# A change to a kernel

A Trainium2 kernel in raw Bass. Each change is traced through the code before it is run; then its result is given, and at the end why.

## The inputs

The reference program's inputs, by name, type and shape:

~~~text
x: float32 [16, 128, 256]
ctx_1024: float32 [16, 128, 256]
mask_BxS2_ff1: float32 [16, 128]
L0_xattn_Wq: float32 [256, 256]
L0_xattn_bq: float32 [256]
L0_xattn_Wk: float32 [256, 256]
L0_xattn_bk: float32 [256]
L0_xattn_Wv: float32 [256, 256]
L0_xattn_bv: float32 [256]
L0_xattn_Wo: float32 [256, 256]
L0_xattn_bo: float32 [256]
L0_ffn_Wr: float32 [256, 8]
L0_ffn_rb: float32 [8]
L0_ffn_W1: float32 [8, 256, 512]
L0_ffn_W2: float32 [8, 512, 256]
L0_ffn_W3: float32 [8, 256, 512]
L0_ffn_Ws1: float32 [256, 512]
L0_ffn_Ws2: float32 [512, 256]
L0_ffn_Ws3: float32 [256, 512]
L1_xattn_Wq: float32 [256, 256]
L1_xattn_bq: float32 [256]
L1_xattn_Wk: float32 [256, 256]
L1_xattn_bk: float32 [256]
L1_xattn_Wv: float32 [256, 256]
L1_xattn_bv: float32 [256]
L1_xattn_Wo: float32 [256, 256]
L1_xattn_bo: float32 [256]
L1_ffn_router_weight: float32 [16, 256]
L1_ffn_e_bias: float32 [16]
L1_ffn_gate_w: float32 [16, 128, 256]
L1_ffn_up_w: float32 [16, 128, 256]
L1_ffn_down_w: float32 [16, 256, 128]
L1_ffn_sh_gate_w: float32 [256, 256]
L1_ffn_sh_up_w: float32 [256, 256]
L1_ffn_sh_down_w: float32 [256, 256]
~~~

## The kernel

This version passes the check below. Parts that the changes do not touch are left out, as marked.

~~~python
from contextlib import ExitStack
import numpy as np
import concourse.bass as bass
from concourse import mybir
B, S, D = 16, 128, 256
HEADS, HD = 16, 16
P = 128
KT = D // P
BLK = 4
NBLK = B // BLK
TOK = B * S
N = BLK * S
GRP = 4
NG = HEADS // GRP
# ... lines 15 to 21 left out
TILE = 256
TILES = (TOK * TOP0 + E0 * (TILE - 1)) // TILE
XW = D + 2
SHARED = UNITS - 2
BIG = 3.3895313892515355e38
def program(nc, x, ctxT, maskrow, tab_in, ident_in, aw, ab, arow, rw, rrow, fw, sort_in, empty_in, sorted_x, summed, out):
# ... lines 28 to 33 left out
    with ctx:
        def sb(stack, name, shape, dt):
            return stack.enter_context(nc.sbuf_tensor(name, shape, dt))
        def sem(name):
            return ctx.enter_context(nc.semaphore(name))
        xres = sb(ctx, "xres", [P, B, D], F32)
# ... lines 40 to 51 left out
        zero_col = sb(ctx, "zero_col", [P, 1], F32)
        spare_col = sb(ctx, "spare_col", [P, 1], F32)
        rope_tab = sb(ctx, "rope_tab", [P, 2, 2, S], F32)
        empty_row = sb(ctx, "empty_row", [P, 2, XW], F32)
# ... lines 56 to 66 left out
        NE, TOPS = [E0, E1], [TOP0, TOP1]
# ... lines 68 to 80 left out
        ctx_raw = sb(at, "ctx_raw", [P, KT, N], F32)
        ctx_hi = sb(at, "ctx_hi", [P, KT, N], F32R)
        ctx_lo = sb(at, "ctx_lo", [P, KT, N], F32R)
# ... lines 84 to 123 left out
        xn_all = sb(ft, "xn_all", [P, B, XW], F32)
# ... lines 125 to 145 left out
        bank = [ctx.enter_context(nc.psum_tensor(f"bank{i}", [P, 512], F32)) for i in range(8)]
# ... lines 147 to 150 left out
        s_x = [sem(f"s_x{n}") for n in range(NBLK)]
# ... lines 152 to 154 left out
        s_vset = sem("s_vset")
# ... lines 156 to 161 left out
        AT = [stage_sems(["aw_in0", "aw_in1", "aw_in2", "aw_hi", "aw_lo", "aw_lov", "ctx_in", "ctx_hi", "ctx_lo",
                          "proj", "raw", "rope", "rot", "q0set", "q1set", "kk", "vps", "vset", "v",
                          "score", "max", "low3", "lowT", "lowset", "lowcopy", "turn", "exp", "pv", "ocopy", "oback", "rden", "o",
                          "oT", "ocopied", "wo", "xadd", "xbo"], l)
              for l in range(2)]
        FF = [stage_sems(["w_in0", "w_in1", "w_hi", "w_lo", "up", "act", "hid", "hhi", "hlo", "y", "acc",
                          "route"], l) for l in range(2)]
        RT = {n: sem(n) for n in ("rprod", "rT", "rturn", "rcopy", "rfun_in", "rfun")}
# ... lines 170 to 176 stand in the diff
            if n < 2:
                return ((0, 2), (6, 2))[m // 2][n] + k
            return slot_bank(m // 2, n, (X0, X1)[k])
# ... lines 180 to 187 left out
        K0, K1, Q0, Q1, V0, V1, X0, X1 = "k0", "k1", "q0", "q1", "v0", "v1", "x0", "x1"
        PLAN = [{0: ((1, K0), (1, K1)), 1: ((1, Q0), (1, Q1)), 2: ((1, V0), (1, V1)),
                 3: ((2, X0), (2, K0)), 4: ((2, X1), (2, K1)), 5: ((2, Q0), (2, Q1)), 6: ((2, V0), (2, V1)),
                 7: ((3, X0), (3, K0)), 8: ((3, X1), (3, K1)), 9: ((3, Q0), (3, Q1)), 10: ((3, V0),), 11: ((3, V1),)},
                {0: ((1, Q0), (1, V1)), 1: ((1, Q1),), 2: ((2, X0), (2, X1)),
                 3: ((2, K0),), 4: ((2, K1),), 5: ((2, Q0), (2, Q1)), 6: ((2, V0), (2, V1)),
                 7: ((3, K0), (3, X0)), 8: ((3, K1), (3, X1)), 9: ((3, Q0), (3, Q1)), 10: ((3, V0),), 11: ((3, V1),)}]
        AHEAD = [((0, K0), (0, K1), (0, Q0), (0, Q1)),
                 ((0, K0), (0, K1), (1, K0), (1, K1), (0, Q0), (0, Q1))]
        def items_of(l, b):
            return PLAN[l].get(b, ())
        UNIT_ORDER = [[p for p in AHEAD[l] + tuple(q for b in sorted(PLAN[l]) for q in PLAN[l][b])
                       if p[1] in (K0, K1, Q0, Q1)] for l in range(2)]
# ... lines 201 to 211 left out
        STEPS = 2 * NBLK
# ... lines 213 to 228 left out
        def _(sp):
            def load_x(n):
                sp.dma_start(xres[:, BLK * n:BLK * (n + 1), :],
                             x[BLK * n:BLK * (n + 1)].rearrange("b s d -> s b d")).then_inc(s_x[n], 16)
            sp.dma_start(ctx_raw[:], ctxT[:, :, 0:N]).then_inc(AT[0]["ctx_in"], 16)
# ... lines 234 to 240 left out
            sp.dma_start(bv_row[0][:], arow[0][0:1, :].to_broadcast([P, D])).then_inc(s_bv, 16)
            load_x(2)
            load_x(3)
            def later_constants():
                sp.dma_start(mask_col[:], maskrow.rearrange("o (b t) -> (o t) b", t=S),
                             allow_slow_non_contiguous=True).then_inc(s_in, 16)
                sp.dma_start(bo_row[0][:], arow[0][1:2, :].to_broadcast([P, D])).then_inc(s_in, 16)
                sp.dma_start(bias_col[1][:], ab[1]).then_inc(s_in, 16)
                sp.dma_start(bv_row[1][:], arow[1][0:1, :].to_broadcast([P, D])).then_inc(s_in, 16)
                sp.dma_start(bo_row[1][:], arow[1][1:2, :].to_broadcast([P, D])).then_inc(s_in, 16)
                for l in range(2):
                    sp.dma_start(route_w[l][:], rw[l]).then_inc(s_in, 16)
                    sp.dma_start(route_b[l][:], rrow[l].to_broadcast([P, NE[l]])).then_inc(s_in, 16)
            for l in range(2):
                a, f, J = AT[l], FF[l], JT[l]
                if l > 0:
                    sp.wait_ge(TS["w_lo"], 2 * TILES - 2)
                    sp.dma_start(ctx_raw[:], ctxT[:, :, 0:N]).then_inc(a["ctx_in"], 16)
                    sp.wait_ge(TS["ycopy"], TILES)
# ... lines 260 to 277 stand in the diff
                    sp.wait_ge(a["ctx_lo"], n + 1)
                    sp.dma_start(ctx_raw[:], ctxT[:, :, n * N + N:n * N + 2 * N]).then_inc(a["ctx_in"], 16)
                if l == 0:
                    sp.dma_start(empty_row[:], empty_in).then_inc(TS["const_in"], 16)
                    sp.wait_ge(TS["const_in"], 16)
                    for c in range(2):
# ... lines 284 to 291 stand in the diff
                for par in range(2):
                    sp.dma_start(w_raw[:, par, 0:768 * J], fw[l][par + (0 if l else SHARED), :, :]).then_inc(f[f"w_in{par}"], 16)
                if l == 0:
# ... lines 295 to 298 left out
                    def tile_x(it, q):
# ... lines 300 to 304 left out
                        rows = sorted_x[ds(j * TILE, TILE), :] if not isinstance(it, int) else \
                            sorted_x[j * TILE:(j + 1) * TILE, :]
                        sp.dma_start(xs[:, q], rows.rearrange("(c p) d -> p c d", p=P)).then_inc(TS[f"x_in{q}"], 16)
# ... lines 308 to 314 stand in the diff
                        tile_x(pair + 1, 1)
                    if TILES % 2:
                        tile_x(PAIRS, 0)
                    continue
                with sp.Fori(1, HALF) as it:
                    for par in range(2):
                        sp.wait_ge(f["w_lo"], it * 2 + par - 1)
                        src = fw[l][ds(it * 2 + par, 1), :, :].rearrange("u p c -> p (u c)")
                        sp.dma_start(w_raw[:, par, 0:768 * J], src).then_inc(f[f"w_in{par}"], 16)
            for n in range(NBLK):
                sp.wait_ge(FF[1]["acc"], ((UNITS - 1) * NBLK + n + 1) * BLK)
                sp.dma_start(out[BLK * n:BLK * (n + 1)].rearrange("b s d -> s b d"),
                             xres[:, BLK * n:BLK * (n + 1), :]).then_inc(s_store, 16)
            sp.wait_ge(s_store, 16 * NBLK)
        @block.gpsimd
        def _(pool):
            def add_bias(m, n, bo, a):
                pool.wait_ge(LN["ln_xn"], 4 * (NBLK * m + n) + 4)
                rows = xres[:, BLK * n:BLK * (n + 1), :]
                nc.gpsimd.tensor_tensor(rows, rows, bo[:].unsqueeze(1).to_broadcast([P, BLK, D]),
                                        ALU.add).then_inc(a["xbo"], 1)
# ... lines 336 to 347 left out
            def context_low(a, m):
                pool.wait_ge(a["ctx_hi"], m + 1)
                nc.gpsimd.tensor_tensor(ctx_lo[:], ctx_raw[:], ctx_hi[:].bitcast(F32),
                                        ALU.subtract).then_inc(a["ctx_lo"], 1)
            def sorting():
# ... lines 353 to 365 left out
                nc.gpsimd.tensor_copy(xn_all[:, :, D], sort_c[:, NSORT:NSORT + B]).then_inc(TS["tlabel"], 1)
                for r in range(2):
# ... lines 368 to 372 left out
                    nc.gpsimd.tensor_copy(xn_all[:, :, D + 1], place_w[:, r, :]).then_inc(TS["tlabel"], 1)
                    pool.wait_ge(TS["tlabel"], r + 2)
                    for b in range(B):
                        nc.gpsimd.indirect_dma_start(
                            out=sorted_x, out_offset=bass.IndirectOffsetOnAxis(ap=place[:, r, b:b + 1], axis=0),
                            in_=xn_all[:, b, :], in_offset=None,
                            bounds_check=TILES * TILE - 1, oob_is_err=True).then_inc(TS["scatter"], 16)
# ... lines 380 to 383 left out
                    pool.wait_ge(TS[f"x_in{j % 2}"], 16 * (j // 2 + 1))
                    nc.gpsimd.tensor_copy(tile_w[:, j, :], xs[:, j % 2, :, D + 1]).then_inc(TS["tlabel"], 1)
                    nc.gpsimd.tensor_copy(tile_to[:, j, :], number).then_inc(TS["tlabel"], 1)
# ... lines 387 to 392 stand in the diff
                        nc.gpsimd.indirect_dma_start(
                            out=summed, out_offset=bass.IndirectOffsetOnAxis(ap=tile_to[:, j, c:c + 1], axis=0),
                            in_=y_sb[:, j % 2, c, :], in_offset=None, bounds_check=TOK + TILE, oob_is_err=True,
                            compute_op=ALU.add).then_inc(TS[f"y_out{j % 2}"], 16)
# ... lines 397 to 405 left out
            nc.gpsimd.memset(zero_col[:], 0.0).then_inc(s_set, 1)
# ... lines 407 to 413 left out
            for l in range(2):
# ... lines 415 to 425 left out
                def three_parts(b):
                    pool.wait_ge(a["max"], NG * (b + 1))
                    if b >= 2:
                        pool.wait_ge(a["lowT"], b - 1)
                    parts = low_col[:, b % 2, :].rearrange("p (r c) -> p r c", r=NG)
# ... lines 431 to 445 left out
                if l == 0:
                    rotate(0, K0)
                    pool.wait_ge(a["aw_hi"], 3)
                    nc.gpsimd.tensor_tensor(aw_lo[:, V_W].rearrange("p k d -> p (k d)"), aw_raw[:, 0, :],
                                            aw_hi[:, V_W].rearrange("p k d -> p (k d)").bitcast(F32),
# ... lines 451 to 458 stand in the diff
                    if l == 0:
                        for m, item in items_of(l, b - 1):
                            if item == Q1:
                                rotate(m, item)
                    if b in ((2, 6), (0, 6))[l]:
                        context_low(a, 2 + b // 4)
# ... lines 465 to 468 left out
                    if l == 0:
                        for m, item in items_of(l, b):
                            if item in (K0, K1, Q0):
# ... lines 472 to 489 left out
        def _(act):
            def deviation(m, n):
                act.wait_ge(LN["ln_var"], 4 * (NBLK * m + n) + 4)
                nc.scalar.activation(std[:, n, :], meanvar[:, n, :, 1], ACT.Sqrt,
# ... lines 494 to 499 stand in the diff
                    dst = xn_all[:, BLK * n + t, 0:D] if m % 2 else xn[:, n % 2, t, :]
                    nc.scalar.activation(dst, xres[:, BLK * n + t, :], ACT.Identity, bias=shift[:, n, t:t + 1],
                                         scale=rstd[:, n, t:t + 1]).then_inc(LN["ln_xn"], 1)
            def high(m, n, halves=range(KT)):
                for k in halves:
                    act.wait_ge(LN["ln_T"], 2 * (NBLK * m + n) + k + 1)
                    nc.scalar.activation(xT_hi[:, k, N * n:N * (n + 1)], bank[ln_bank(m, n, k)][:],
                                         ACT.Copy).then_inc(LN["ln_hi"], 1)
            def router_copy(l, n):
                rows = slice(0, 2 * NE[l])
# ... lines 510 to 512 left out
                nc.scalar.activation(router_rows(l, n), bank[router_bank(n)][rows, :],
                                     ACT.Copy).then_inc(RT["rT"], 1)
            def tile_weights_high(it, s):
                act.wait_ge(TS[f"w_in{s}"], it * 16 + 16)
                if s == 2 and isinstance(it, int) and it == 0:
                    act.wait_ge(FF[0]["y"], STEPS * 2)
# ... lines 519 to 572 left out
            for l in range(2):
# ... lines 574 to 579 left out
                def context_high(m):
                    act.wait_ge(a["ctx_in"], m * 16 + 16)
                    if m:
                        act.wait_ge(a["vps"], 2 * m)
                    nc.scalar.activation(ctx_hi[:], ctx_raw[:], ACT.Copy).then_inc(a["ctx_hi"], 1)
                def unit_out(m, item):
# ... lines 586 to 596 left out
                    src = bank[unit_bank(l, m, item)][:]
# ... lines 598 to 600 left out
                    else:
                        for h in range(2):
                            nc.scalar.activation(q_half[:, m % 2, 1, h, :], src, ACT.Identity, bias=q_bias[:, h:h + 1],
# ... lines 604 to 611 left out
                def low_copy(b):
                    act.wait_ge(a["lowT"], b + 1)
                    nc.scalar.activation(low_row[:, b % 2, :], bank[low_bank(l, b)][:, 0:P], ACT.Copy).then_inc(a["lowcopy"], 1)
                def exponential(b, r):
                    act.wait_ge(a["turn"], b + 1)
                    nc.scalar.activation(prob[:, b % 2, r, :], bank[4 + r][:], ACT.Exp,
                                         bias=mask_col[:, b:b + 1] if l else zero_col[:]).then_inc(a["exp"], 1)
                def output_copy(b):
                    act.wait_ge(a["pv"], b + 1)
                    nc.scalar.activation(o_turned[:, b % 2, :], bank[0][:], ACT.Copy).then_inc(a["ocopy"], 1)
                def output_turned_copy(b):
                    act.wait_ge(a["oT"], b + 1)
# ... lines 624 to 630 stand in the diff
                        if b in (14, 15):
                            normal(2 * l + 1, b - 14)
                        exponential(b, 0)
# ... lines 634 to 638 left out
                        if l == 0 and (b // BLK + 1, Q0) in items_of(l, b - 1):
                            unit_out(b // BLK + 1, Q0)
                        exponential(b, 2)
                        exponential(b, 3)
                        for m, item in items_of(l, b):
                            if l == 1 and item in (K0, K1, Q0, Q1):
                                unit_out(m, item)
                            elif item in (X0, X1):
                                high(2 * l, m, [(X0, X1).index(item)])
                            elif item in (K0, K1, Q0, Q1):
# ... lines 649 to 651 left out
                        if l == 0 and (b // BLK + 1, Q1) in items_of(l, b - 1):
                            unit_out(b // BLK + 1, Q1)
                        if b in ((2, 6), (0, 6))[l]:
                            context_high(2 + b // 4)
                        if l == 0 and b == 0:
                            deviation(0, 2)
                            deviation(0, 3)
                        if b == 12:
                            deviation(2 * l + 1, 0)
                            deviation(2 * l + 1, 1)
                    deviation(2 * l + 1, 2)
                    output_copy(B - 1)
                    output_turned_copy(B - 2)
                    high(2 * l + 1, 0)
                    output_turned_copy(B - 1)
                    normal(2 * l + 1, 2)
                    high(2 * l + 1, 1)
                if l == 0:
# ... lines 670 to 672 left out
                    deviation(0, 0)
                    normal(0, 0)
                    weights_high([1])
                    high(0, 0)
                    weights_high([2])
                    for item in (Q0, Q1):
                        unit_out(0, item)
# ... lines 680 to 686 stand in the diff
                    for item in (K0, K1):
                        unit_out(0, item)
                    context_high(1)
# ... lines 690 to 706 stand in the diff
                router_copy(l, 1)
                deviation(2 * l + 1, NBLK - 1)
                normal(2 * l + 1, NBLK - 1)
# ... lines 710 to 715 left out
                def router_function():
                    act.wait_ge(RT["rfun_in"], l + 1)
                    nc.scalar.activation(rt[1][:, :, 0:E], rt[1][:, :, 0:E],
                                         ACT.Exp if l == 0 else ACT.Sigmoid).then_inc(RT["rfun"], 1)
                def between(ls, j):
# ... lines 721 to 725 left out
                    if l == 0 and ls >= STEPS - 2 and j == 0:
                        tile_weights_high(0, ls - (STEPS - 2))
# ... lines 728 to 763 left out
        def _(dve):
            def statistics(m, n):
                for t in range(BLK):
                    nc.vector.bn_stats(stats[:, n % 2, t, :], xres[:, BLK * n + t, :]).then_inc(LN["ln_stat"], 1)
                for t in range(BLK):
                    dve.wait_ge(LN["ln_stat"], 4 * (NBLK * m + n) + t + 1)
                    nc.vector.bn_aggr(meanvar[:, n, t, :], stats[:, n % 2, t, :]).then_inc(LN["ln_var"], 1)
            def scales(m, n):
                dve.wait_ge(LN["ln_std"], (NBLK * m + n) + 1)
                nc.vector.reciprocal(rstd[:, n, :], std[:, n, :]).then_inc(LN["ln_rstd"], 1)
                dve.wait_ge(LN["ln_rstd"], 2 * (NBLK * m + n) + 1)
                nc.vector.scalar_tensor_tensor(out=shift[:, n, :], in0=meanvar[:, n, :, 0], scalar=-1.0,
                                               in1=rstd[:, n, :], op0=ALU.mult, op1=ALU.mult).then_inc(LN["ln_rstd"], 1)
            def low(m, n, halves=range(KT)):
                for k in halves:
                    dve.wait_ge(LN["ln_hi"], 2 * (NBLK * m + n) + k + 1)
                    cols = slice(N * n, N * (n + 1))
                    nc.vector.tensor_tensor(xT_lo[:, k, cols], bank[ln_bank(m, n, k)][:],
                                            xT_hi[:, k, cols].bitcast(F32), ALU.subtract).then_inc(LN["ln_lo"], 1)
            def route(l, f):
# ... lines 784 to 802 left out
                else:
                    V.tensor_tensor(a1, prods[:, :, 1, :], lg, ALU.add).then_inc(RT["rfun_in"], 1)
# ... lines 805 to 865 left out
                if l == 0:
                    for r in range(2):
# ... lines 868 to 870 left out
                        if r == 0:
                            V.tensor_reduce(place_w[:, r], hit[:], AX.X, ALU.add).then_inc(TS["idx"], 1)
# ... lines 873 to 898 left out
            def tiles_experts(V, link):
# ... lines 900 to 902 left out
                link(V.tensor_tensor(cmp_t[:], end.unsqueeze(1).to_broadcast([P, TILES, E]),
                                     tile_c.unsqueeze(2).to_broadcast([P, TILES, E]), ALU.is_le))
                link(V.tensor_reduce(of_tile[:], cmp_t[:], AX.X, ALU.add))
                link(V.tensor_scalar(of_tile[:], of_tile[:], float(E - 1), float(2 * P), ALU.min, ALU.mult))
                link(V.tensor_scalar(w_row[:, 0], of_tile[:], lane, None, ALU.add))
                link(V.tensor_scalar(w_row[:, 1], w_row[:, 0], float(P), None, ALU.add))
# ... lines 909 to 917 left out
            def tile_step(it, s, ahead, more):
# ... lines 919 to 923 left out
                dve.wait_ge(TS["hhi"], it * 4 + (s + 1))
                nc.vector.tensor_tensor(hid_lo[:, s % 2, 0, :], hid[:, s % 2, :],
                                        hid_hi[:, s % 2, 0, :].bitcast(F32),
# ... lines 927 to 937 stand in the diff
                    dve.wait_ge(f["y"], step_no(it, ls) * 2 + (sub // 2 + 1))
                    if not (first and ls < NBLK):
                        dve.wait_ge(f["acc"], (step_no(it, ls) - NBLK) * 4 + (sub + 1))
                    rows = xres[:, BLK * n + sub, :]
                    nc.vector.scalar_tensor_tensor(
                        out=rows, in0=bank[4 + 2 * (ls % 2) + sub // 2][:, D * (sub % 2):D * (sub % 2 + 1)],
                        scalar=gate[:, ds(it * 2 + par, 1), BLK * n + sub] if not isinstance(it, int)
                        else gate[:, it * 2 + par, BLK * n + sub:BLK * n + sub + 1],
                        in1=rows, op0=ALU.mult, op1=ALU.add).then_inc(f["acc"], 1)
# ... lines 947 to 954 left out
            def experts(f, J, it, first, between=None, begin=0):
                for ls in range(begin, STEPS):
# ... lines 957 to 966 left out
            def first_constants():
                dve.wait_ge(s_in, 16 * 9)
                dve.wait_ge(s_mask, 16)
                nc.vector.tensor_scalar(mask_b[:], mask_f[:], 1.0, -BIG, ALU.not_equal, ALU.mult).then_inc(s_vset, 1)
                nc.vector.tensor_scalar(mask_col[:], mask_col[:], 1.0, -BIG, ALU.not_equal, ALU.mult).then_inc(s_vset, 1)
                nc.vector.tensor_scalar(q_bias[:], quarter_col[:], bias_col[1][:, 3:4], None, ALU.mult).then_inc(s_vset, 1)
            def picks():
                dve.wait_ge(s_ident, 16)
                nc.vector.tensor_reduce(half_col[:], ident[:].rearrange("p (r j d) -> p j r d", r=NG, j=2), AX.XY,
                                        ALU.add).then_inc(s_cols, 1)
                strips = ident[:].rearrange("p (r c) -> p r c", r=NG)
                nc.vector.tensor_reduce(pick_col[:], strips[:, :, 0:3 * GRP].rearrange("p r (k h) -> p h r k", k=3), AX.XY,
                                        ALU.add).then_inc(s_cols, 1)
                nc.vector.tensor_reduce(first_col[:], strips[:, :, 0], AX.X, ALU.add).then_inc(s_cols, 1)
                dve.wait_ge(s_cols, 3)
                nc.vector.tensor_scalar(quarter_col[:], half_col[:], 0.25, None, ALU.mult).then_inc(s_cols, 1)
                nc.vector.tensor_copy(first_row[:], first_col[:].to_broadcast([P, P])).then_inc(s_cols, 1)
                dve.wait_ge(s_cols, 5)
            def pick_rows():
                nc.vector.tensor_copy(ident_bf[:], ident[:]).then_inc(s_picks, 1)
                nc.vector.tensor_copy(pick[:], pick_col[:].unsqueeze(2).to_broadcast([P, GRP, P])).then_inc(s_picks, 1)
            for l in range(2):
                a, f, J = AT[l], FF[l], JT[l]
                def weights_low(steps):
                    for i in steps:
                        w = W_ORDER[l][i]
                        done = a["aw_lov"] if w == V_W else a["aw_lo"]
                        dve.wait_ge(a["aw_hi"], i + 1)
                        nc.vector.tensor_tensor(aw_lo[:, w].rearrange("p k d -> p (k d)"), aw_raw[:, i % 2, :],
                                                aw_hi[:, w].rearrange("p k d -> p (k d)").bitcast(F32),
                                                ALU.subtract).then_inc(done, 1)
                def unit_build(m, item):
# ... lines 999 to 1003 left out
                    src = bank[unit_bank(l, m, item)]
                    if l == 1:
                        for h in range(2):
                            nc.vector.tensor_scalar(q_half[:, m % 2, 0, h, :], src[:], bias_col[1][:, 2:3],
                                                    quarter_col[:, h:h + 1], ALU.add, ALU.mult).then_inc(a["q0set"], 1)
# ... lines 1009 to 1018 left out
                    for c, dst in enumerate((qk, rope_b)):
                        nc.vector.scalar_tensor_tensor(
                            out=dst[:, r].rearrange("p (b s) -> p b s", b=BLK),
                            in0=flat.rearrange("p (b s) -> p b s", b=BLK),
                            scalar=bias_col[0][:, 2 * q + r:2 * q + r + 1],
                            in1=rope_tab[:, int(q), c].unsqueeze(1).to_broadcast([P, BLK, S]),
                            op0=ALU.add, op1=ALU.mult).then_inc(a["rope"], 1)
                    dve.wait_ge(a["rope"], 3 * u + 2)
                    nc.vector.stream_shuffle(rope_b[:, r], rope_b[:, r], PAIR).then_inc(a["rope"], 1)
                def values(m, item):
# ... lines 1029 to 1031 left out
                    dve.wait_ge(a["vps"], 2 * m + h + 1)
                    src = bank[unit_bank(l, m, item)]
                    for c in range(2):
                        nc.vector.tensor_tensor(v_full[:, m % 2, 2 * h + c, :, 0:HD],
                                                src[:, D * c:D * (c + 1)].rearrange("p (h d) -> p h d", h=HEADS),
                                                bv_row[l][:].rearrange("p (h d) -> p h d", h=HEADS),
                                                ALU.add).then_inc(a["v"], 1)
                def made_item(m, item):
                    if item in (V0, V1):
                        values(m, item)
                    elif item in (X0, X1):
# ... lines 1043 to 1050 stand in the diff
                    if b >= 2:
                        dve.wait_ge(a["low3"], 4 * (b - 1))
                    for r in range(NG):
# ... lines 1054 to 1057 left out
                def output(b):
# ... lines 1059 to 1062 left out
                    nc.vector.tensor_tensor(o_sb[:, b % 2], back[:, :, 0:HD],
                                            rden[:, b % 2].unsqueeze(2).to_broadcast([P, HEADS, HD]),
                                            ALU.mult).then_inc(a["o"], 1)
                def residual(b):
                    dve.wait_ge(a["xbo"], b // BLK + 1)
                    dve.wait_ge(a["wo"], b + 1)
                    nc.vector.tensor_tensor(xres[:, b, :], bank[wo_bank(b)][:, 0:D], xres[:, b, :],
                                            ALU.add).then_inc(a["xadd"], 1)
                def next_statistics(n):
                    dve.wait_ge(a["xadd"], BLK * (n + 1))
                    statistics(2 * l + 1, n)
                def attend():
                    for b in range(B):
                        if b < B - 1:
                            lowest(b + 1)
                        if l == 0:
                            for m, item in items_of(l, b - 1):
                                if item == Q1:
                                    made_item(m, item)
                        if l == 0 and b == 1:
                            scales(0, 2)
                            scales(0, 3)
                        if b in (10, 11):
                            next_statistics(b - 10)
                        if b == 13:
                            scales(2 * l + 1, 0)
                            scales(2 * l + 1, 1)
# ... lines 1090 to 1095 left out
                        for m, item in items_of(l, b):
                            if l == 1 or item != Q1:
                                made_item(m, item)
                    scales(2 * l + 1, 2)
                    residual(B - 3)
                    output(B - 1)
                    low(2 * l + 1, 0)
# ... lines 1103 to 1109 stand in the diff
                    scales(0, 0)
                    picks()
                    dve.wait_ge(s_first, 16 * 2)
                    unit_build(0, K0)
                    weights_low([1])
                    low(0, 0)
                    for item in (K1, Q0, Q1):
# ... lines 1117 to 1120 left out
                    dve.wait_ge(s_x[1], 16)
                    statistics(0, 1)
                    pick_rows()
                    scales(0, 1)
                    lowest(0)
                    low(0, 1)
                    for n in range(2, NBLK):
# ... lines 1128 to 1155 stand in the diff
                next_statistics(NBLK - 1)
                low(2 * l + 1, 1)
                low(2 * l + 1, 2)
                scales(2 * l + 1, NBLK - 1)
                parts = route(l, f)
                def between(ls, j):
                    next(parts, None)
                    if l == 0 and ls >= STEPS - 2 and j == 0:
                        tile_weights_low(0, ls - (STEPS - 2))
                hidden(f, J, 0, 0, 0)
                if l == 0:
                    hidden(f, J, 0, 0, 1)
                    low(1, NBLK - 1)
# ... lines 1169 to 1176 left out
                else:
                    hidden_low(f, J, 0, 0, 0)
                    low(3, NBLK - 1)
# ... lines 1180 to 1182 left out
                if l == 0:
# ... lines 1184 to 1186 left out
                    dve.wait_ge(f["acc"], STEPS * BLK)
# ... lines 1188 to 1206 left out
        def _(pe):
            def rows_turned(m, n, k):
                pe.wait_ge(LN["ln_xn"], 4 * (NBLK * m + n) + 4)
                for t in range(BLK):
                    src = xn_all[:, BLK * n + t, 0:D] if m % 2 else xn[:, n % 2, t, :]
                    last = nc.tensor.transpose(bank[ln_bank(m, n, k)][:, P * t:P * (t + 1)],
                                               src[:, P * k:P * (k + 1)], ident[:])
                last.then_inc(LN["ln_T"], 1)
# ... lines 1215 to 1236 left out
            def down(f, J, it, ls, first):
                par = ls // NBLK
                pe.wait_ge(f["hlo"], tile_no(it, ls, J, J))
                if not (first and ls < 2):
                    pe.wait_ge(f["acc"], (step_no(it, ls) - 1) * 4)
                for sub in range(BLK):
                    rows = slice(P * sub, P * (sub + 1))
# ... lines 1244 to 1249 left out
                    dst = bank[4 + 2 * (ls % 2) + sub // 2][:, D * (sub % 2):D * (sub % 2 + 1)]
# ... lines 1251 to 1254 left out
            def ranks():
                pe.wait_ge(TS["const"], 2)
                pe.wait_ge(TS["pick"], 2)
                dst = bank[7][:, 256:256 + (B + 1) * E0]
# ... lines 1259 to 1328 left out
            for l in range(2):
                a, f, J = AT[l], FF[l], JT[l]
                def unit(m, item):
# ... lines 1332 to 1335 left out
                    if item in (K0, K1):
                        pe.wait_ge(a["ctx_lo"], m + 1)
# ... lines 1338 to 1343 left out
                def values(m, item):
                    pe.wait_ge(a["ctx_lo"], m + 1)
                    h = (V0, V1).index(item)
                    for c in range(2):
                        rows = slice(P * (2 * h + c), P * (2 * h + c + 1))
# ... lines 1349 to 1351 left out
                    last.then_inc(a["vps"], 1)
# ... lines 1353 to 1359 left out
                def scores(b):
# ... lines 1361 to 1371 left out
                    cols = slice(S * c, S * (c + 1))
                    for u in range(KT):
                        for h in range(2):
                            for r in range(NG):
                                rows = slice(32 * r, 32 * r + 32)
                                at_col = 256 * u + S * h
                                last = nc.tensor.matmul(bank[r][:, at_col:at_col + S], q_half[rows, n % 2, u, h, cols],
                                                        k_full[rows, n % 2, u, cols], start=(u == 0 and h == 0),
                                                        stop=(l == 0 and u == KT - 1 and h == 1))
                    if l == 1:
                        for r in range(NG):
                            rows = slice(32 * r, 32 * r + 32)
                            last = nc.tensor.matmul(bank[r][:].rearrange("p (h t) -> p h t", h=GRP), first_row[rows, :],
                                                    mask_b[rows, S * b:S * (b + 1)].unsqueeze(1).to_broadcast([32, GRP, S]),
                                                    start=False, stop=True)
                    last.then_inc(a["score"], 1)
                def scores_turned(b):
                    n, c = divmod(b, BLK)
                    if b >= 1:
                        pe.wait_ge(a["exp"], NG * b)
                    for m, item in items_of(l, b - 1):
                        banks_read(m, item)
                    if b >= 1:
                        pe.wait_ge(a["lowcopy"], b + 1)
                    cols = slice(S * c, S * (c + 1))
                    for u in range(KT):
                        for r in range(NG):
# ... lines 1399 to 1404 stand in the diff
                        for r in range(NG):
                            rows = slice(32 * r, 32 * r + 32)
                            last = nc.tensor.matmul(bank[4 + r][:, S * h:S * (h + 1)], pick[rows, h, :],
                                                    low_row[rows, b % 2, :], start=False, stop=(h == GRP - 1))
                    last.then_inc(a["turn"], 1)
                def banks_read(m, item):
                    if item in (X0, X1):
                        pe.wait_ge(LN["ln_lo"], 2 * (NBLK * 2 * l + m) + (X0, X1).index(item) + 1)
                    elif item in (V0, V1):
                        pe.wait_ge(a["v"], 4 * m + 2 * (V0, V1).index(item) + 2)
                    elif l == 0 and m:
                        pe.wait_ge(a["raw"], unit_no(l, m, item) - 3)
                    elif l == 0:
                        pe.wait_ge(a["rope"], 3 * unit_no(l, m, item) + 2)
                    elif item in (K0, K1):
                        pe.wait_ge(a["kk"], 2 * m + unit_no(l, m, item) % 2 + 1)
                    else:
                        pe.wait_ge(a[f"q{unit_no(l, m, item) % 2}set"], 2 * m + 2)
                def lows_turned(b):
                    if b >= 1:
                        pe.wait_ge(a["exp"], NG * (b - 1) + low_bank(l, b) - 3)
# ... lines 1426 to 1428 left out
                def weighed(b):
                    n, c = divmod(b, BLK)
                    pe.wait_ge(a["exp"], NG * (b + 1))
# ... lines 1432 to 1435 left out
                    if b + 2 < B:
                        pe.wait_ge(a["max"], NG * (b + 2) + 1)
# ... lines 1438 to 1446 left out
                def turned_back(b):
                    pe.wait_ge(a["ocopy"], b + 1)
                    for g in range(NG):
                        last = nc.tensor.transpose(bank[0][:, S * g:S * (g + 1)], o_turned[:, b % 2, S * g:S * (g + 1)],
                                                   ident[:])
                    last.then_inc(a["oback"], 1)
                def output_turned(b):
                    pe.wait_ge(a["o"], b + 1)
                    pe.wait_ge(a["max"], NG * (b + 3) + 2 if b + 3 < B else NG * B)
                    if b >= 1:
                        pe.wait_ge(a["ocopied"], b)
                    for k in range(KT):
                        src = o_sb[:, b % 2, 8 * k:8 * (k + 1), :].rearrange("p h d -> p (h d)")
                        last = nc.tensor.transpose(bank[1][:, P * k:P * (k + 1)], src, ident[:])
                    last.then_inc(a["oT"], 1)
                def projected(b):
                    pe.wait_ge(a["ocopied"], b + 1)
                    pe.wait_ge(a["max"], NG * (b + 4) + 3 if b + 4 < B else NG * B)
# ... lines 1465 to 1470 left out
                                                start=(k == 0), stop=(k == KT - 1))
                    last.then_inc(a["wo"], 1)
                def attend():
# ... lines 1474 to 1480 stand in the diff
                            scores(1)
                        if b >= 1:
                            weighed(b - 1)
# ... lines 1484 to 1489 left out
                        for i, item in enumerate(items_of(l, b)):
                            pe.wait_ge(a["exp"], NG * b + i + 1)
# ... lines 1492 to 1498 left out
                    for k in range(KT):
                        rows_turned(2 * l + 1, 0, k)
# ... lines 1501 to 1511 left out
                def router_products(n):
# ... lines 1513 to 1515 left out
                    pairs = [(p[:, k, N * n:N * (n + 1)], k) for k in range(KT) for p in (xT_hi, xT_lo)]
# ... lines 1517 to 1520 left out
                if l == 0:
                    pe.wait_ge(a["aw_lo"], 1)
                    unit(0, K0)
                    pe.wait_ge(s_ident, 16)
                    for k in range(KT):
                        rows_turned(0, 0, k)
                    unit(0, K1)
                    pe.wait_ge(a["aw_lo"], 2)
                    unit(0, Q0)
                    unit(0, Q1)
                    pe.wait_ge(a["aw_lov"], 1)
                    values(0, V0)
                    values(0, V1)
                    pe.wait_ge(s_cols, 5)
# ... lines 1535 to 1547 stand in the diff
                    make_item(0, K1)
                    pe.wait_ge(a["aw_lov"], 1)
                    make_item(0, V0)
                    make_item(0, V1)
# ... lines 1552 to 1561 stand in the diff
                    banks_read(0, V1)
                    pe.wait_ge(s_cols, 5)
                    for m, item in ((1, K0), (1, K1), (1, V0)):
# ... lines 1565 to 1577 stand in the diff
                router_turn(l, 1)
                up(l, f, J, 0, 0, True)
                if l == 0:
                    for k in range(KT):
                        rows_turned(1, NBLK - 1, k)
# ... lines 1583 to 1590 left out
                else:
                    router_products(2)
                    for k in range(KT):
                        rows_turned(3, NBLK - 1, k)
# ... lines 1595 to 1604 left out
                if l == 0:
                    experts(l, f, J, 0, True, True, last_bank_read)
                    pe.wait_ge(f["acc"], STEPS * BLK)
# ... lines 1608 to 1625 left out
def kernel(**inputs):
# ... lines 1627 to 1637 left out
    arrays["ctxT"] = tiles(a["ctx_1024"].reshape(TOK, D).T)
# ... lines 1639 to 1657 left out
    rows = [np.arange(E0) * TILE, (np.arange(E0)[None, :] < np.arange(E0)[:, None]).reshape(-1), np.arange(TILES)]
# ... lines 1659 to 1684 left out
    sorted_x = nc.dram_tensor("sorted_x", (TILES * TILE, XW), _mybir.dt.float32, kind="Internal").ap()
    summed = nc.dram_tensor("summed", (1 + TOK + TILE, D), _mybir.dt.float32, kind="Internal").ap()
# ... lines 1687 to 1691 left out
~~~

## The check

Each version is built for the chip and then run in the instruction-level simulator with its race detector on. The run must end, and the outputs must be finite and agree with the reference within bounds. A version can fail by a data race, a semaphore race, a deadlock, NaN or inf, wrong values, a read of memory that it has not written, or a refusal by the build. The simulator fills memory that was never written with NaN and refuses most reads of bytes that still belong to an earlier tile.

## Change 1, to the kernel above

~~~diff
--- before.py
+++ after.py
@@ -170,7 +170,7 @@
         TS = stage_sems(["const_in", "const", "pick", "rank", "idx", "scatter", "tlabel", "w_in0", "w_in1",
                          "w_in2", "w_in3", "w_hi", "w_lo",
                          "x_in0", "x_in1", "xT", "xhi", "xlo", "up", "act", "hid", "hhi", "hlo", "down", "ycopy",
-                         "y_out0", "y_out1", "add"], "tile")
+                         "y_out0", "y_out1", "begun"], "tile")
         def ln_bank(m, n, k):
             if m % 2:
                 return ((4, 5), (6, 7), (4, 5), (6, 5))[n][k]
@@ -260,18 +260,19 @@
                 for i, w in enumerate(W_ORDER[l]):
                     if l == 0 and i < 2:
                         continue
+                    if l == 1 and i == 2:
+                        sp.wait_ge(a["ctx_lo"], 1)
+                        sp.dma_start(ctx_raw[:], ctxT[:, :, N:2 * N]).then_inc(a["ctx_in"], 16)
                     if i >= 2:
                         sp.wait_ge(a["aw_lo"], 1)
                     sp.dma_start(aw_raw[:, i % 2, :], aw[l][:, W_FROM[l][w], :]).then_inc(a[f"aw_in{i % 2}"], 16)
                 sp.dma_start(aw_out[:].rearrange("p k d -> p (k d)"), aw[l][:, OUT_FROM[l], :]).then_inc(a["aw_in2"], 16)
                 if l == 1:
-                    sp.wait_ge(a["ctx_lo"], 1)
-                    sp.dma_start(ctx_raw[:], ctxT[:, :, N:2 * N]).then_inc(a["ctx_in"], 16)
                     for q in range(2):
                         sp.wait_ge(TS[f"y_out{q}"], 32 * ((TILES + 1 - q) // 2))
                     for n in range(NBLK):
                         src = summed[1 + N * n:1 + N * (n + 1), :].rearrange("(b s) d -> s b d", s=S)
-                        sp.dma_start(xn_all[:, BLK * n:BLK * (n + 1), 0:D], src).then_inc(s_x[n], 16)
+                        sp.dma_start(xres[:, BLK * n:BLK * (n + 1), :], src).then_inc(s_x[n], 16)
                 if l == 0:
                     later_constants()
                 for n in range(l, NBLK - 1):
@@ -284,8 +285,8 @@
                         dst = sorted_x.rearrange("(t c p) d -> c p t d", c=2, p=P)[c]
                         src = empty_row[:, c, :].unsqueeze(1).to_broadcast([P, TILES, XW])
                         sp.dma_start(dst, src).then_inc(TS["const_in"], 16)
-                    dst = summed[1:1 + TOK + TILE, :].rearrange("(p r) d -> p r d", p=P)
-                    src = empty_row[:, 0, 0:D].unsqueeze(1).to_broadcast([P, (TOK + TILE) // P, D])
+                    dst = summed[1 + TOK:1 + TOK + TILE, :].rearrange("(p r) d -> p r d", p=P)
+                    src = empty_row[:, 0, 0:D].unsqueeze(1).to_broadcast([P, TILE // P, D])
                     sp.dma_start(dst, src).then_inc(TS["const_in"], 16)
                 sp.wait_ge(a["vps"], 2 * NBLK)
                 sp.wait_ge(a["proj"], 4 * NBLK)
@@ -308,7 +309,10 @@
                     sp.wait_ge(TS["scatter"], 16 * 2 * B)
                     tile_x(0, 0)
                     tile_x(0, 1)
-                    sp.wait_ge(f["acc"], STEPS * BLK)
+                    for n in range(NBLK):
+                        sp.wait_ge(f["acc"], (NBLK + n + 1) * BLK)
+                        dst = summed[1 + N * n:1 + N * (n + 1), :].rearrange("(b s) d -> s b d", s=S)
+                        sp.dma_start(dst, xres[:, BLK * n:BLK * (n + 1), :]).then_inc(TS["begun"], 16)
                     sp.dma_start(mask_f[:], maskrow.to_broadcast([P, TOK])).then_inc(s_mask, 16)
                     with sp.Fori(0, PAIRS - 1) as pair:
                         tile_x(pair + 1, 0)
@@ -387,6 +391,8 @@
                 def tile_sum(j):
                     pool.wait_ge(TS["ycopy"], j + 1)
                     pool.wait_ge(TS["tlabel"], 3 + 2 * j + 2)
+                    if j == 0:
+                        pool.wait_ge(TS["begun"], 16 * NBLK)
                     if j:
                         pool.wait_ge(TS[f"y_out{(j - 1) % 2}"], 32 * ((j - 1) // 2 + 1))
                     for c in range(2):
@@ -451,8 +457,9 @@
                                             ALU.subtract).then_inc(a["aw_lov"], 1)
                     for item in (K1, Q0, Q1):
                         rotate(0, item)
-                context_low(a, 1)
                 three_parts(0)
+                if l == 0:
+                    context_low(a, 1)
                 for b in range(B):
                     if b + 1 < B:
                         three_parts(b + 1)
@@ -494,6 +501,8 @@
                                      bias=eps_col[:]).then_inc(LN["ln_std"], 1)
             def root_table():
                 nc.scalar.activation(spare_col[:], eps_col[:], ACT.Sqrt)
+            def exp_table():
+                nc.scalar.activation(spare_col[:], zero_col[:], ACT.Exp)
             def normal(m, n):
                 act.wait_ge(LN["ln_rstd"], 2 * (NBLK * m + n) + 2)
                 for t in range(BLK):
@@ -624,7 +633,9 @@
                     nc.scalar.activation(oT[:, b % 2].rearrange("p k t -> p (k t)"), bank[1][:, 0:KT * P],
                                          ACT.Copy).then_inc(a["ocopied"], 1)
                 def attend():
+                    high(2 * l, 1, [0])
                     low_copy(0)
+                    high(2 * l, 1, [1])
                     for b in range(B):
                         if b in ((3, 5), (1, 4))[l]:
                             normal(2 * l, 2 + b // 4)
@@ -680,7 +691,7 @@
                     context_high(1)
                     deviation(0, 1)
                     normal(0, 1)
-                    high(0, 1)
+                    exp_table()
                 else:
                     context_high(0)
                     weights_high(range(3))
@@ -690,17 +701,17 @@
                     root_table()
                     deviation(2, 0)
                     normal(2, 0)
-                    act.wait_ge(s_vset, 3)
-                    high(2, 0)
                     for item in (K0, K1):
                         unit_out(1, item)
+                    deviation(2, 1)
+                    high(2, 0)
+                    normal(2, 1)
+                    act.wait_ge(s_vset, 3)
                     for item in (Q0, Q1):
                         unit_out(0, item)
-                    deviation(2, 1)
-                    normal(2, 1)
-                    high(2, 1)
                     deviation(2, 2)
                     deviation(2, 3)
+                    exp_table()
                 attend()
                 high(2 * l + 1, 2)
                 router_copy(l, 0)
@@ -927,11 +938,6 @@
                                         ALU.subtract).then_inc(TS["hlo"], 1)
                 if ahead:
                     tile_weights_low(it + s // 2, (s + 2) % 4)
-            def tiles_back(n):
-                dve.wait_ge(s_x[n], 32)
-                rows = xres[:, BLK * n:BLK * (n + 1), :]
-                nc.vector.tensor_tensor(rows, xn_all[:, BLK * n:BLK * (n + 1), 0:D], rows, ALU.add).then_inc(TS["add"], 1)
-                dve.wait_ge(TS["add"], n + 1)
             def acc(f, it, ls, subs, first):
                 par, n = divmod(ls, NBLK)
                 for sub in subs:
@@ -1043,8 +1049,10 @@
                         low(2 * l, m, [(X0, X1).index(item)])
                     else:
                         unit_build(m, item)
-                def context_low():
-                    dve.wait_ge(a["ctx_hi"], 1)
+                def context_low(m):
+                    dve.wait_ge(a["ctx_hi"], m + 1)
+                    if m:
+                        dve.wait_ge(a["vps"], 2 * m)
                     nc.vector.tensor_tensor(ctx_lo[:], ctx_raw[:], ctx_hi[:].bitcast(F32),
                                             ALU.subtract).then_inc(a["ctx_lo"], 1)
                 def lowest(b):
@@ -1103,7 +1111,7 @@
                     residual(B - 2)
                     residual(B - 1)
                 if l == 0:
-                    context_low()
+                    context_low(0)
                     weights_low([0])
                     dve.wait_ge(s_x[0], 16)
                     statistics(0, 0)
@@ -1128,28 +1136,27 @@
                         dve.wait_ge(s_x[n], 16)
                         statistics(0, n)
                 else:
-                    context_low()
+                    context_low(0)
                     weights_low(range(2))
                     first_constants()
                     pick_rows()
-                    tiles_back(0)
-                    statistics(2, 0)
-                    weights_low([2])
-                    scales(2, 0)
                     for item in (V0, V1):
                         values(0, item)
+                    context_low(1)
+                    weights_low([2])
+                    for n in range(3):
+                        dve.wait_ge(s_x[n], 32)
+                        statistics(2, n)
+                        if n == 0:
+                            scales(2, 0)
+                    scales(2, 1)
+                    low(2, 0)
                     values(1, V0)
-                    tiles_back(1)
-                    low(2, 0)
-                    statistics(2, 1)
                     unit_build(0, Q0)
-                    scales(2, 1)
-                    tiles_back(2)
+                    dve.wait_ge(s_x[3], 32)
+                    statistics(2, 3)
                     lowest(0)
-                    statistics(2, 2)
                     low(2, 1)
-                    tiles_back(3)
-                    statistics(2, 3)
                     scales(2, 2)
                     scales(2, 3)
                 attend()
@@ -1399,6 +1406,7 @@
                             rows = slice(32 * r, 32 * r + 32)
                             nc.tensor.matmul(bank[4 + r][:, 256 * u:256 * u + 256], k_full[rows, n % 2, u, cols],
                                              q_half[rows, n % 2, u, :, cols], start=(u == 0), stop=False)
+                def lows_added(b):
                     if b == 0:
                         pe.wait_ge(a["lowcopy"], 1)
                     for h in range(GRP):
@@ -1474,7 +1482,9 @@
                     for b in range(B):
                         if 1 <= b < B - 1:
                             scores(b + 1)
-                        scores_turned(b)
+                        if b >= 1:
+                            scores_turned(b)
+                        lows_added(b)
                         if b == 0:
                             banks_read(1, X0)
                             banks_read(1, X1)
@@ -1535,13 +1545,14 @@
                     banks_read(0, V0)
                     banks_read(0, V1)
                     scores(0)
-                    for k in range(KT):
-                        pe.wait_ge(a["max"], NG)
-                        rows_turned(0, 1, k)
+                    for item in (K0, K1, Q0, Q1):
+                        banks_read(0, item)
+                    scores_turned(0)
+                    pe.wait_ge(a["max"], NG)
+                    rows_turned(0, 1, 0)
                     pe.wait_ge(s_picks, 2 * l + 2)
                     lows_turned(0)
-                    for item in (K0, K1, Q0, Q1):
-                        banks_read(0, item)
+                    rows_turned(0, 1, 1)
                 else:
                     pe.wait_ge(a["aw_lo"], 1)
                     make_item(0, K0)
@@ -1552,10 +1563,10 @@
                     for item in (K0, K1):
                         banks_read(0, item)
                         make_item(1, item)
+                    for k in range(KT):
+                        rows_turned(2, 0, k)
                     banks_read(0, V0)
                     make_item(1, V0)
-                    for k in range(KT):
-                        rows_turned(2, 0, k)
                     pe.wait_ge(a["aw_lo"], 2)
                     unit(0, Q0)
                     unit(0, Q1)
@@ -1565,13 +1576,14 @@
                         banks_read(m, item)
                     pe.wait_ge(s_vset, 3)
                     scores(0)
-                    for k in range(KT):
-                        pe.wait_ge(a["max"], NG)
-                        rows_turned(2, 1, k)
+                    for m, item in ((0, Q0), (0, Q1), (0, X0), (0, X1)):
+                        banks_read(m, item)
+                    scores_turned(0)
+                    pe.wait_ge(a["max"], NG)
+                    rows_turned(2, 1, 0)
                     pe.wait_ge(s_picks, 2 * l + 2)
                     lows_turned(0)
-                    for m, item in ((0, Q0), (0, Q1), (0, X0), (0, X1)):
-                        banks_read(m, item)
+                    rows_turned(2, 1, 1)
                 attend()
                 pe.wait_ge(a["xadd"], B)
                 router_turn(l, 0)
~~~

### Trace

1. Hunks in order.
   - TS swaps "add" for "begun".
   - SP, l=1: the ctx_raw load of N:2N moves ahead of weight 2, and `summed` now loads into `xres`, not `xn_all`.
   - `summed` zeroing covers only rows 1+TOK onward.
   - SP, l=0: `xres` is stored to `summed` per block, incrementing `begun`.
   - Pool `tile_sum(0)` waits for begun 64. Pool `context_low(a, 1)` moves after `three_parts(0)` and runs for l=0 only.
   - ACT: `exp_table` writes spare_col. `high(2*l, 1)` moves into attend, split around `low_copy(0)`. The l=1 order changes.
   - DVE: `tiles_back` goes, `context_low(m)` is general, and the l=1 order changes.
   - PE: `scores_turned` splits off `lows_added`. `scores_turned(0)` moves before `rows_turned(.,1,.)`, and `rows_turned(2,0)` moves before `make_item(1, V0)`.

2. `summed`: who writes each row before an accumulate reads it?
   - Tail rows 1+2048 to 1+2048+256 are written as [128, 2, 256], 256/128 = 2 rows per partition, the same shape as the source. const_in still gets five DMAs (80).
   - Rows 1 to 2048 come from four stores of 512 rows each.
   - The scatter-add reads its destination. `tile_sum(0)` waits `TS["begun"], 16 * NBLK` = 64, which is every increment, so sharing one semaphore among four DMAs leaves no ambiguity. Later j follow on Pool and through y_out. Row 0 was outside the zeroed range before as well.

3. Is `xres` final when stored?
   - SP waits acc at (4+n+1)*4: 20, 24, 28, 32. Step ls=4+n is par 1 of block n, after par 0 at ls=n, so both shared units have been added.
   - The last threshold is 32 = STEPS*BLK, the removed wait's value, so the mask_f load keeps its order.

4. Reloading `xres` at l=1: can it overtake the begun stores or an accumulate?
   - SP waits both y_out totals. These follow Pool's wait for begun 64, hence the stores' reads are done.
   - The loads increment s_x[n] to 32, and DVE waits 32 for n=0..2 in the loop and for n=3 explicitly before `statistics`. `normal` follows via ln_rstd, and `add_bias` via ln_xn.
   - The lost add is replaced by accumulating onto the stored x, so the value is the same sum. `tiles_back` carried the only printed use of `add`.

5. ctx chunk 1 at l=1.
   - SP waits ctx_lo 1 and loads ctx_raw. DVE's `context_low(0)` produced that after ctx_hi 1, so both readers of chunk 0 are finished.
   - DVE `context_low(1)` waits ctx_hi 2 and vps 2. vps 2 comes from `values(0, V1)`, after the K units on PE. The Trainium skill's TensorE page says matmuls complete in program order, so all ctx_lo readers are done.
   - Pool's next one, m=2, waits ctx_hi 3, itself behind vps 4, which needs ctx_lo 2. The increments from DVE and Pool are therefore ordered.
   - ACT's `context_high(1)` for l=1 comes after `unit_out(0, item)` for K0 and K1 and before `root_table()`. Pool needed the same ctx_hi 2 previously.

6. l=0 Pool order: does delaying `context_low(1)` behind `three_parts(0)` form a cycle?
   - `three_parts(0)` needs max 4, from `lowest(0)`, from `scores(0)`, none of which needs ctx_lo 2. The first user is unit (1,K0) at PLAN b=0.
   - SP stops at ctx_lo 2 only after `load_x` and `later_constants`. No cycle.

7. l=1 queues by hand.
   - DVE: values(0), context_low(1), weight 2, statistics(2,0), scales(2,0), statistics 1 and 2, scales(2,1), low(2,0).
   - ACT: deviation(2,0), normal(2,0), unit_out(1,K0/K1), deviation(2,1), high(2,0), normal(2,1).
   - scales(2,0) needs ln_std 9, already issued on ACT. unit_out(1,K*) needs PE after ctx_lo 2, which DVE gave earlier. deviation(2,1) needs ln_var 40, from statistics(2,1), which precedes scales(2,1) (ln_std 10).
   - high(2,0) needs ln_T 17 and 18, from PE after ln_xn 36. low(2,0) then needs ln_hi 17 and 18. normal(2,1) needs ln_rstd 20. All are satisfied in order.
   - PE's `banks_read(0, V0)` needs v 2, and Q needs aw_lo 2 from weight 2; both are earlier on DVE. statistics(2,2) reuses stats slot 0 after scales(2,0), whose wait for ln_std 9 stands behind ln_var 36 from that slot's bn_aggr.

8. `rows_turned(2,0)` writes banks `((0, 2), (6, 2))[1][0] + k` = 6, 7. Could (0,V0) be there, unread?
   - The unit_bank body is left out. The waits before `scores_turned(0)`, which takes banks 4 to 7, are Q0, Q1, X0, X1. Those before `scores(0)`, banks 0 to 3, are (0,V1), (1,K0), (1,K1), (1,V0).
   - Those two sets fill eight banks, with X at 6 and 7, and (1,V0) follows the read of (0,V0). This places V0 among 0 to 3, on the printed waits.

9. `scores_turned(0)` now leaves open groups in banks 4 to 7 while `lows_turned(0)` runs. Is low_bank(l,0) in 4 to 7, destroying partial sums?
   - Its definition is left out. In the former order `scores_turned(0)` wrote banks 4 to 7 with start=True before the line `if b == 0: pe.wait_ge(a["lowcopy"], 1)`, so a low bank there would already have been overwritten before ACT read it. For b=0 the bank is thus outside 4 to 7.
   - `rows_turned(.,1,.)` uses banks 2 and 3, formerly written just before `lows_turned(0)` with no drain between, so it is not 2 or 3 either. Banks 0 and 1 remain, and max 4 is waited on before them.
   - No first_mm reaches the open groups' banks.

10. Split `high`: ACT order is ln_T for k=0, lowT 1, ln_T for k=1. PE order is rows_turned k=0, lows_turned(0), rows_turned k=1, which matches. DVE `low(.,1)` comes after `lowest(0)`, which frees max. PE waits ln_lo (X0, X1 of block 1) before `scores(1)`, and DVE issues low(.,1) before `lowest(1)`. `lows_added(0)` keeps the lowcopy 1 wait. For b≥1, `scores_turned` followed by `lows_added` equals the old body.

11. `exp_table` reads zero_col, set by Pool's memset, earlier than `exponential` did. At l=0 ACT has just passed `context_high(1)`, behind vps 2, behind PE's aw_lov 1, which Pool increments after the memset and its later rotate. spare_col [128,1] has no printed reader, and between `root_table` and `exp_table` ACT waits ln_rstd in `normal`, which DVE raises behind ln_std from an ACT instruction later than `root_table`.

12. No fault was met. The riskiest new access is the open score group in banks 4 to 7 across `lows_turned(0)`. It is closed by the late `pe.wait_ge(a["lowcopy"], 1)` for b=0, which already required the low bank to lie elsewhere. The next riskiest, accumulating onto `summed`, is closed by `pool.wait_ge(TS["begun"], 16 * NBLK)`. The forecast is a pass, with residual doubt in the left-out bank functions.

Verdict before the run: it passes the check (chance of passing: 83 in 100).

### Result

The version passed the check. It also gave the right result on a Trainium2 chip.

## Why change 1 passed

A near version failed with a data race:

~~~text
PsumBankConflict: PSUM bank conflict (core 0): PE WRITE(bank7) and the earlier Activation READ(bank7) both use PSUM bank 7, partitions 0-31, and nothing orders them: the earlier instruction is Activation instruction #33 and engine PE is only synchronized with Activation instructions through #32.
Prior Instruction I-1243 : ACT Activation wait:S[lowT_0]>=2 out=[dt.bfloat16@low_row_set+128:[[256, 128], [1, 128]]] in=[dt.float32@bank7_set:[[512, 128], [1, 128]], 0, 1, 0] func=ActivationFunctionType.Copy  update:S[lowcopy_0]++1
[cut]
~~~

From that version to this one:

~~~diff
--- before.py
+++ after.py
@@ -1399,4 +1399,6 @@
                     for m, item in items_of(l, b - 1):
                         banks_read(m, item)
+                    if b >= 1:
+                        pe.wait_ge(a["lowcopy"], b + 1)
                     cols = slice(S * c, S * (c + 1))
                     for u in range(KT):
@@ -1406,5 +1408,6 @@
                                              q_half[rows, n % 2, u, :, cols], start=(u == 0), stop=False)
                 def lows_added(b):
-                    pe.wait_ge(a["lowcopy"], b + 1)
+                    if b == 0:
+                        pe.wait_ge(a["lowcopy"], 1)
                     for h in range(GRP):
                         for r in range(NG):
~~~

The easiest place to break is where `scores_turned` and `lows_added` part. Score matmuls with `start=(u == 0)` write `bank[4 + r]`, all of banks 4 to 7. For b of 1 or more the low bank lies among them: `lows_turned` waits `NG * (b - 1) + low_bank(l, b) - 3`, so bank 7 at b=1 asks for exp 4.

ACT's `low_copy(1)` must therefore finish reading before `scores_turned(1)` writes. The line that ensures it is `pe.wait_ge(a["lowcopy"], b + 1)` under `if b >= 1`, ahead of the matmuls. The exp wait, `NG * b` = 4, covers ACT only through the exponentials of b=0, and `low_copy(1)` is issued after them.

The near version had that wait only in `lows_added`, behind the score matmuls. Its message shows the result: Activation #33, waiting `S[lowT_0]>=2` (so `low_copy(1)`), reads bank 7 while PE is synchronized only through #32. The PE writer is not named; likely it is the r=3 score matmul of `scores_turned(1)`.

At b=0 the wait has to stay late: `scores_turned(0)` is now issued before `lows_turned(0)`, which produces the low that `low_copy(0)` awaits. The deciding rule comes from the message, and the Trainium skill's PSUM page agrees: two engines on one bank and quadrant must be ordered.

The trace in hindsight. The forecast was right. Step 10 decided it, in one clause: for b of 1 or more, `scores_turned` then `lows_added` "equals the old body", which keeps the early lowcopy wait. It did not run b=1, where bank 7 is both the low bank and a score bank, and step 12 credited the late b=0 wait instead.

Recounted and sound: acc 20, 24, 28, 32; begun 64; ln_std 9 and 10; ln_var 40; ln_xn 36; ln_T 17 and 18; ln_rstd 20.

Steps 8 and 9 rested on left-out bank functions. The run reports no conflict at those places, which settles these doubts for the simulator.

To carry over. When a function that writes PSUM banks is split or issued earlier, check for a middle trip that the wait for another engine's read of those banks still stands before the first write, and separately that on the first trip the wait does not precede the work that feeds it.
